# A change to a kernel

A Trainium2 kernel in Tile for eight cores. Each change is traced through the code before it is run; then its result is given, and at the end why.

## The inputs

From the reference program:

~~~python
kernel_name = 'mk_seq_preln_d1_jaxref_r8_290538'
~~~

The reference program's inputs, by name, type and shape, before any split over the cores:

~~~text
L0_attn_x: bfloat16 [4, 1024, 128]
L0_attn_wq: bfloat16 [128, 128]
L0_attn_wk: bfloat16 [128, 128]
L0_attn_wv: bfloat16 [128, 128]
L0_attn_wo: bfloat16 [128, 128]
L0_attn_bo: bfloat16 [128]
L0_ffn_router_w: bfloat16 [8, 128]
L0_ffn_w1: bfloat16 [8, 256, 128]
L0_ffn_b1: bfloat16 [8, 256]
L0_ffn_w2: bfloat16 [8, 128, 256]
L0_ffn_b2: bfloat16 [8, 128]
~~~

## The kernel

This version passes the check below.

~~~python
from concourse import mybir, bass
from concourse.replica_groups import get_cc_xor_peer_info
BF = mybir.dt.bfloat16
F32 = mybir.dt.float32
ACT = mybir.ActivationFunctionType
ALU = mybir.AluOpType
ENG = mybir.EngineType
def input_shard_spec():
    return {"L0_attn_x": (("core_a", "core_b"), None, None)}
def kernel(tc, ins, outs):
    nc = tc.nc
    out = outs[0]
    x = ins["L0_attn_x"]
    mult, add, sub, vmax, vmin = ALU.mult, ALU.add, ALU.subtract, ALU.max, ALU.min
    peh = nc.tensor.partition_id() % 2
    dvh = nc.vector.partition_id() % 2
    poh = nc.gpsimd.partition_id() % 2
    with (
        tc.sbuf_pool(name="const", bufs=1) as cp,
        tc.sbuf_pool(name="work", bufs=1) as wp,
        tc.sbuf_pool(name="gel", bufs=5) as gp,
        tc.psum_pool(name="psm", bufs=1) as pm,
    ):
        ov = out.rearrange("b s h -> (b s) h").rearrange("(r p j) h -> p r (j h)", r=8, p=128)
        every = wp.tile([128, 2, 8, 256], BF, name="every")
        ob = wp.tile([128, 2, 256], BF, name="ob")
        w1T = wp.tile([128, 16, 128], BF, name="w1T")
        w2T = wp.tile([128, 16, 128], BF, name="w2T")
        xm = wp.tile([128, 512], BF, name="xm")
        cB = wp.tile([128, 512], BF, name="cB")
        at = wp.tile([128, 512], BF, name="at")
        wT = wp.tile([128, 3, 128], BF, name="wT")
        cx = wp.tile([128, 32, 16], BF, name="cx")
        with tc.manual_schedule(), tc.psum_pool(name="psa", bufs=1) as pa:
            xa = wp.tile([128, 8, 128], BF, name="xa")
            xv = x[0, :, :].rearrange("(g p j) h -> p g j h", g=2, j=4)
            wn = wp.tile([128, 4, 128], BF, name="wn")
            nc.sync.dma_start(out=xa[:].rearrange("p (g j) h -> p g j h", g=2), in_=xv)
            nc.scalar.dma_start(out=wn[:, 0, :], in_=ins["L0_attn_wk"][:, :])
            nc.scalar.add_instruction(mybir.InstLoadActFuncSet(
                name=nc.get_next_instruction_name(), act_func_set_id=6,
                engine=ENG.Activation, ins=[], outs=[]))
            for i, n in ((1, "wq"), (2, "wv"), (3, "wo")):
                nc.sync.dma_start(out=wn[:, i, :], in_=ins["L0_attn_" + n][:, :])
            w1n = wp.tile([128, 16, 128], BF, name="w1n")
            nc.sync.dma_start(out=w1n[:], in_=ins["L0_ffn_w1"][:, :, :].rearrange("e (q c) h -> (e q) c h", c=16))
            b1 = wp.tile([128, 16], BF, name="b1")
            nc.sync.dma_start(out=b1[:], in_=ins["L0_ffn_b1"][:, :].rearrange("e (q c) -> (e q) c", c=16))
            bo_col = wp.tile([128, 1], BF, name="bo_col")
            nc.sync.dma_start(out=bo_col[:], in_=ins["L0_attn_bo"][:].rearrange("(p o) -> p o", o=1))
            w2n = wp.tile([128, 8, 256], BF, name="w2n")
            rwn = wp.tile([8, 128], BF, name="rwn")
            nc.sync.dma_start(out=rwn[:], in_=ins["L0_ffn_router_w"][:, :])
            b2n = wp.tile([8, 128], BF, name="b2n")
            nc.sync.dma_start(out=b2n[:], in_=ins["L0_ffn_b2"][:, :])
            nc.sync.dma_start(out=w2n[:], in_=ins["L0_ffn_w2"][:, :, :].rearrange("e h f -> h e f"))
            bo_row = wp.tile([1, 128], BF, name="bo_row")
            nc.sync.dma_start(out=bo_row[:], in_=ins["L0_attn_bo"][:].rearrange("(o p) -> o p", o=1))
            ones = cp.tile([128, 256], BF, name="ones")
            nc.vector.memset(ones[:], 1.0)
            mean = cp.tile([128, 1], BF, name="mean")
            nc.vector.memset(mean[:], 1.0 / 128)
            eps5 = cp.tile([128, 1], F32, name="eps5")
            nc.vector.memset(eps5[:], 1e-5)
            eps6 = cp.tile([128, 1], F32, name="eps6")
            nc.vector.memset(eps6[:], 1e-6)
            onesz = cp.tile([128, 128], BF, name="onesz")
            nc.vector.memset(onesz[:], 1.0)
            nc.vector.memset(onesz[:, 0:1], 0.0)
            e0 = cp.tile([1, 128], BF, name="e0")
            nc.vector.memset(e0[:], 0.0)
            nc.vector.memset(e0[:, 0:1], 1.0)
            ksb = wp.tile([128, 112], BF, name="ksb")
            nc.vector.memset(ksb[:], 0.0)
            def diagm(name, off, dia, n=128):
                t = cp.tile([n, n], BF, name=name)
                nc.gpsimd.memset(t[:], off)
                nc.gpsimd.affine_select(out=t[:], in_=t[:], compare_op=ALU.not_equal, fill=dia,
                                        base=0, pattern=[[-1, n]], channel_multiplier=1)
                return t
            def band(t, n, width, chan, val):
                nc.gpsimd.memset(t[:], val)
                nc.gpsimd.affine_select(out=t[:], in_=t[:], compare_op=ALU.is_ge, fill=0.0,
                                        base=0, pattern=[[1, n]], channel_multiplier=-chan)
                nc.gpsimd.affine_select(out=t[:], in_=t[:], compare_op=ALU.is_ge, fill=0.0,
                                        base=width - 1, pattern=[[-1, n]], channel_multiplier=chan)
            ident = diagm("ident", 0.0, 1.0)
            cen = diagm("cen", -1.0 / 128, 127.0 / 128)
            m16 = cp.tile([128, 16], BF, name="m16")
            nc.gpsimd.memset(m16[:], 1.0)
            nc.gpsimd.affine_select(out=m16[:], in_=m16[:], compare_op=ALU.is_ge, fill=0.0,
                                    base=0, pattern=[[-8, 16]], channel_multiplier=1)
            nc.gpsimd.affine_select(out=m16[:], in_=m16[:], compare_op=ALU.is_ge, fill=0.0,
                                    base=7, pattern=[[8, 16]], channel_multiplier=-1)
            mask = cp.tile([128, 16, 8], BF, name="mask")
            nc.gpsimd.tensor_copy(out=mask[:], in_=m16[:].unsqueeze(2).to_broadcast([128, 16, 8]))
            maskf = mask[:].rearrange("p a b -> p (a b)")
            selD = cp.tile([64, 512], BF, name="selD")
            band(selD, 512, 8, 8, 1.0)
            wu = pm.tile([128, 256], F32, name="wu", tag="o1")
            def warm(n):
                for _ in range(n):
                    nc.tensor.matmul(wu[:], ones[:, 0:128], ones[:], start=True, stop=True)
            warm(10)
            st = wp.tile([128, 8, 6], F32, name="st")
            mv = wp.tile([128, 8, 2], F32, name="mv")
            lv = wp.tile([128, 8], F32, name="lv")
            rs = wp.tile([128, 8], F32, name="rs")
            def loc(h, j):
                return bass.ds(h * 4 + j, 1) if j < 4 else bass.ds((1 - h) * 4 + j - 4, 1)
            def stats(g):
                def ag(j):
                    nc.vector.bn_aggr(out=mv[:, j, :], in_=st[:, j, :])
                for i in range(4):
                    j = 4 * g + i
                    nc.vector.bn_stats(out=st[:, j, :], in_=xa[:, loc(dvh, j), :].rearrange("p a b -> p (a b)"))
                    if i:
                        ag(j - 1)
                ag(4 * g + 3)
            def rstd(g):
                s = slice(4 * g, 4 * g + 4)
                nc.scalar.activation(out=lv[:, s], in_=mv[:, s, 1], func=ACT.Ln, bias=eps5[:], scale=1.0)
                nc.scalar.activation(out=rs[:, s], in_=lv[:, s], func=ACT.Exp, scale=-0.5)
            xT = wp.tile([128, 2, 512], BF, name="xT")
            xTps = []
            def xtrans(g):
                t = pa.tile([128, 512], BF, name="xTp", tag=f"c{g}")
                for i in range(4):
                    nc.tensor.transpose(t[:, i * 128:(i + 1) * 128],
                                        xa[:, loc(peh, 4 * g + i), :].rearrange("p a b -> p (a b)"), ident[:])
                xTps.append(t)
            wTp = pm.tile([128, 4, 128], BF, name="wTp", tag="o0")
            wTr = wp.tile([128, 4, 128], BF, name="wTr")
            stats(0)
            stats(1)
            nc.tensor.transpose(wTp[:, 0, :], wn[:, 0, :], ident[:])
            nc.scalar.copy(out=wTr[:, 0, :], in_=wTp[:, 0, :])
            xtrans(0)
            nc.scalar.copy(out=xT[:, 0, :], in_=xTps[0][:])
            wkc = pm.tile([128, 128], F32, name="wkc", tag="m0")
            nc.tensor.matmul(wkc[:], cen[:], wTr[:, 0, :], start=True, stop=True)
            nc.scalar.copy(out=wT[:, 0, :], in_=wkc[:])
            rstd(0)
            xtrans(1)
            nc.tensor.transpose(wTp[:, 1, :], wn[:, 1, :], ident[:])
            nc.tensor.transpose(wTp[:, 2, :], wn[:, 2, :], ident[:])
            warm(1)
            nc.scalar.copy(out=wTr[:, 1:3, :], in_=wTp[:, 1:3, :])
            nc.scalar.copy(out=xT[:, 1, :], in_=xTps[1][:])
            rstd(1)
            krs = []
            def kraw(g):
                kp = pa.tile([128, 4, 128], F32, name="kp", tag=f"c{2 + g}")
                for i in range(4):
                    nc.tensor.matmul(kp[:, i, :], xT[:, g, i * 128:(i + 1) * 128], wT[:, 0, :], start=True, stop=True)
                krs.append(kp)
            kraw(0)
            nc.tensor.transpose(wTp[:, 3, :], wn[:, 3, :], ident[:])
            wqc = pm.tile([128, 2, 128], F32, name="wqc", tag="m1")
            nc.tensor.matmul(wqc[:].rearrange("p a b -> p (a b)"), cen[:],
                             wTr[:, 1:3, :].rearrange("p a b -> p (a b)"), start=True, stop=True)
            warm(2)
            kraw(1)
            warm(2)
            xs = wp.tile([128, 8, 128], BF, name="xs")
            for g in (0, 1):
                h4 = poh * 4 if g == 0 else (1 - poh) * 4
                s4 = slice(4 * g, 4 * g + 4)
                nc.gpsimd.tensor_tensor(out=xs[:, s4, :], in0=xa[:, bass.ds(h4, 4), :],
                                        in1=rs[:, s4].unsqueeze(2).to_broadcast([128, 4, 128]), op=mult)
            w10 = wp.tile([128, 16], BF, name="w10")
            nc.gpsimd.tensor_copy(out=w10[:], in_=w1n[:, :, 0])
            nc.gpsimd.tensor_tensor(out=w1n[:, :, 0], in0=b1[:], in1=w10[:], op=add)
            nident = diagm("nident", 0.0, -1.0)
            nid8 = diagm("nid8", 0.0, -1.0, 8)
            selE = cp.tile([8, 128], BF, name="selE")
            band(selE, 128, 16, 16, 1.0 / 16)
            hident = diagm("hident", 0.0, 0.5)
            ks = wp.tile([128, 2, 512], BF, name="ks")
            ke = wp.tile([128, 2, 512], BF, name="ke")
            kA = wp.tile([128, 8, 128], BF, name="kA")
            kB = wp.tile([128, 8, 128], BF, name="kB")
            def kscale(g):
                nc.vector.tensor_tensor(out=ks[:, g, :].rearrange("p (a b) -> p a b", a=4), in0=krs[g][:],
                                        in1=rs[:, 4 * g:4 * g + 4].unsqueeze(2).to_broadcast([128, 4, 128]), op=mult)
            def kexp(g):
                nc.scalar.activation(out=ke[:, g, :], in_=ks[:, g, :], func=ACT.Exp)
            def flat(t, g):
                return t[:, 4 * g:4 * g + 4, :].rearrange("p a b -> p (a b)")
            def krelu(g):
                nc.vector.tensor_scalar(out=flat(kB, g), in0=ks[:, g, :], scalar1=0.0, scalar2=None, op0=vmax)
            def kmin(g):
                nc.vector.tensor_scalar(out=flat(kA, g), in0=ke[:, g, :], scalar1=1.0, scalar2=None, op0=vmin)
            gT = pm.tile([128, 128], F32, name="gT", tag="m0")
            ksm = pm.tile([128, 1], F32, name="ksm", tag="m1")
            def gmm(g, src, first=False, last=False):
                for j in range(4 * g, 4 * g + 4):
                    f, l = first and j % 4 == 0, last and j % 4 == 3
                    nc.tensor.matmul(ksm[:], src[:, j, :], ones[:, 0:1], start=f, stop=l)
                    nc.tensor.matmul(gT[:], xs[:, j, :], src[:, j, :], start=f, stop=l)
            kscale(0)
            kexp(0)
            nc.scalar.copy(out=wT[:, 1:3, :], in_=wqc[:])
            krelu(0)
            kscale(1)
            kexp(1)
            xsTp = pa.tile([128, 512], BF, name="xsTp", tag="c0")
            for j in range(4):
                nc.tensor.transpose(xsTp[:, j * 128:(j + 1) * 128], xs[:, j, :], ident[:])
            xsT = wp.tile([128, 512], BF, name="xsT")
            nc.vector.tensor_copy(out=xsT[:], in_=xsTp[:])
            warm(1)
            gmm(0, kB, first=True)
            qp = pa.tile([128, 512], F32, name="qp", tag="c1")
            nc.tensor.matmul(qp[:], wT[:, 1, :], xsT[:], start=True, stop=True)
            qe = wp.tile([128, 512], BF, name="qe")
            qA = wp.tile([128, 512], BF, name="qA")
            qB = wp.tile([128, 512], BF, name="qB")
            nc.scalar.activation(out=qe[:], in_=qp[:], func=ACT.Exp)
            nc.scalar.activation(out=qB[:], in_=qp[:], func=ACT.Relu)
            kmin(0)
            krelu(1)
            kmin(1)
            gmm(0, kA)
            gmm(1, kB)
            warm(1)
            gmm(1, kA, last=True)
            nc.vector.tensor_scalar(out=qA[:], in0=qe[:], scalar1=1.0, scalar2=None, op0=vmin)
            def w1trans(g, tag):
                t = pm.tile([128, 4, 128], F32, name="w1p", tag=tag)
                for i in range(4):
                    c = 4 * g + i
                    nc.tensor.matmul(t[:, i, :], w1n[:, c, :], ident[:], start=True, stop=False)
                    nc.tensor.matmul(t[:, i, :], w10[:, c:c + 1].to_broadcast([128, 128]), nident[:], start=False, stop=True)
                return t
            def w1evac(g, t, eng):
                eng(out=w1T[:, 4 * g:4 * g + 4, :], in_=t[:])
            def w2trans(g, tag):
                t = pm.tile([128, 8, 128], BF, name="w2p", tag=tag)
                for i in range(8):
                    nc.tensor.transpose(t[:, i, :], w2n[:, :, 8 * g + i::16], ident[:])
                return t
            def w2evac(g, t):
                nc.vector.tensor_copy(out=w2T[:, 8 * g:8 * g + 8, :], in_=t[:])
            gTs = wp.tile([128, 128], BF, name="gTs")
            nc.vector.tensor_tensor(out=ksb[:, 48:64], in0=m16[:], in1=ksm[:, 0:1].to_broadcast([128, 16]), op=mult)
            nc.scalar.copy(out=gTs[:], in_=gT[:])
            nc.scalar.copy(out=wTr[:, 3, :], in_=wTp[:, 3, :])
            warm(1)
            kvp = pa.tile([128, 128], F32, name="kvp", tag="c2")
            nc.tensor.matmul(kvp[:], gTs[:], wT[:, 2, :], start=True, stop=True)
            den = pa.tile([64, 128], F32, name="den", tag="c3")
            for q_ in (qA, qB):
                for j in range(4):
                    nc.tensor.matmul(den[:], ksb[:, 48 - 16 * j:112 - 16 * j], q_[:, j * 128:(j + 1) * 128],
                                     start=(j == 0 and q_ is qA), stop=(j == 3 and q_ is qB))
            kvb = wp.tile([128, 128], BF, name="kvb")
            nc.vector.tensor_tensor(out=kvb[:], in0=kvp[:], in1=maskf, op=mult)
            w1a = w1trans(0, "m0")
            w1evac(0, w1a, nc.scalar.copy)
            lnd = wp.tile([64, 128], F32, name="lnd")
            rden = wp.tile([64, 128], BF, name="rden")
            nc.scalar.activation(out=lnd[:], in_=den[:], func=ACT.Ln, bias=eps6[0:64, :], scale=1.0)
            nc.scalar.activation(out=rden[:], in_=lnd[:], func=ACT.Exp, scale=-1.0)
            num = pa.tile([128, 512], F32, name="num", tag="c0")
            nc.tensor.matmul(num[:], kvb[:], qA[:], start=True, stop=False)
            nc.tensor.matmul(num[:], kvb[:], qB[:], start=False, stop=True)
            nums = wp.tile([128, 512], F32, name="nums")
            nc.vector.tensor_copy(out=nums[:], in_=num[:])
            misc = pm.tile([128, 264], F32, name="misc", tag="o0")
            nc.tensor.matmul(misc[:, 0:128], wn[:, 3, :], cen[:], start=True, stop=True)
            nc.tensor.matmul(misc[:, 128:256], selE[:], b2n[:], start=True, stop=True)
            nc.tensor.matmul(misc[:, 256:264], rwn[:], ident[0:8, 0:8], start=True, stop=False)
            nc.tensor.matmul(misc[:, 256:264], rwn[:, 0:1].to_broadcast([8, 128]), nid8[:], start=False, stop=True)
            w1b = w1trans(1, "m1")
            w1evac(1, w1b, nc.scalar.copy)
            wob = wp.tile([128, 264], BF, name="wob")
            nc.vector.tensor_copy(out=wob[:], in_=misc[:])
            wocT, b2e, rwh = wob[:, 0:128], wob[:, 128:256], wob[:, 256:264]
            rwl = wp.tile([128, 8], BF, name="rwl")
            nc.vector.tensor_tensor(out=rwl[:], in0=misc[:, 256:264], in1=rwh, op=sub)
            rdb = pa.tile([128, 512], F32, name="rdb", tag="c1")
            for j in range(4):
                nc.tensor.matmul(rdb[:, j * 128:(j + 1) * 128], selD[:, j * 128:(j + 1) * 128], rden[:], start=True, stop=True)
            x2s = []
            for a in (0, 1):
                s = slice(a * 256, (a + 1) * 256)
                x2 = pa.tile([128, 256], F32, name="x2", tag=f"c{2 + a}")
                nc.tensor.matmul(x2[:], cen[:], bo_col[:].to_broadcast([128, 256]), start=True, stop=False)
                nc.tensor.matmul(x2[:], cen[:], xT[:, 0, s], start=False, stop=False)
                x2s.append(x2)
            w1c = w1trans(2, "o0")
            w1evac(2, w1c, nc.scalar.copy)
            for a in (0, 1):
                s = slice(a * 256, (a + 1) * 256)
                nc.vector.tensor_tensor(out=at[:, s], in0=rdb[:, s], in1=nums[:, s], op=mult)
            sq = wp.tile([128, 512], BF, name="sq")
            hi = wp.tile([128, 512], BF, name="hi")
            lo = wp.tile([128, 512], BF, name="lo")
            for a in (0, 1):
                s = slice(a * 256, (a + 1) * 256)
                nc.tensor.matmul(x2s[a][:], wocT, at[:, s], start=False, stop=True)
                nc.scalar.activation(out=sq[:, s], in_=x2s[a][:], func=ACT.Square)
            w1d = w1trans(3, "m0")
            w1evac(3, w1d, nc.vector.tensor_copy)
            lgs = [pm.tile([128, 2, 9], F32, name="lga", tag="o1"), pm.tile([128, 2, 9], F32, name="lgb", tag="m1")]
            lv2 = wp.tile([128, 4], F32, name="lv2")
            r2 = wp.tile([128, 4], F32, name="r2")
            for a in (0, 1):
                s = slice(a * 256, (a + 1) * 256)
                s2 = slice(2 * a, 2 * a + 2)
                for i in (0, 1):
                    j = 2 * a + i
                    nc.tensor.matmul(lgs[a][:, i, 8:9], sq[:, j * 128:(j + 1) * 128], mean[:], start=True, stop=True)
                nc.scalar.activation(out=lv2[:, s2], in_=lgs[a][:, :, 8], func=ACT.Ln, bias=eps5[:], scale=1.0)
                nc.scalar.activation(out=r2[:, s2], in_=lv2[:, s2], func=ACT.Exp, scale=-0.5)
                nc.vector.tensor_copy(out=hi[:, s], in_=x2s[a][:])
                nc.vector.tensor_tensor(out=lo[:, s], in0=x2s[a][:], in1=hi[:, s], op=sub)
                nc.gpsimd.memset(hi[0:1, s], 1.0)
                nc.gpsimd.memset(lo[0:1, s], 0.0)
            nc.scalar.add_instruction(mybir.InstLoadActFuncSet(
                name=nc.get_next_instruction_name(), act_func_set_id=10,
                engine=ENG.Activation, ins=[], outs=[]))
            w2a = w2trans(0, "o0")
            dg = wp.tile([128, 4, 128], BF, name="dg")
            def xmod(a):
                s = slice(a * 256, (a + 1) * 256)
                rb = (pa if a == 0 else pm).tile([128, 256], F32, name="rb", tag=("c0", "m0")[a])
                nc.tensor.matmul(rb[:], e0[:], ones[0:1, 0:256], start=True, stop=False, skip_group_check=True)
                for i in (0, 1):
                    j = 2 * a + i
                    nc.vector.tensor_scalar(out=dg[:, j, :], in0=ident[:], scalar1=r2[:, j:j + 1], scalar2=None, op0=mult)
                    nc.tensor.matmul(rb[:, i * 128:(i + 1) * 128], onesz[:], dg[:, j, :], start=False, stop=(i == 1),
                                     skip_group_check=True)
                nc.vector.tensor_tensor(out=xm[:, s], in0=rb[:], in1=hi[:, s], op=mult)
            def logits(a):
                for i in (0, 1):
                    sj = slice((2 * a + i) * 128, (2 * a + i + 1) * 128)
                    nc.tensor.matmul(lgs[a][:, i, 0:8], hi[:, sj], rwh, start=True, stop=False)
                    nc.tensor.matmul(lgs[a][:, i, 0:8], hi[:, sj], rwl[:], start=False, stop=False)
                    nc.tensor.matmul(lgs[a][:, i, 0:8], lo[:, sj], rwh, start=False, stop=True)
            ls = wp.tile([128, 4, 8], F32, name="ls")
            mx = wp.tile([128, 4, 8], F32, name="mx")
            ms = wp.tile([128, 4], F32, name="ms")
            gsel = wp.tile([128, 4, 8], F32, name="gsel")
            lz = wp.tile([128, 4, 8], F32, name="lz")
            th = wp.tile([128, 4, 8], F32, name="th")
            cw = wp.tile([128, 4, 8], BF, name="cw")
            def router(a):
                s2 = slice(2 * a, 2 * a + 2)
                nc.vector.tensor_tensor(out=ls[:, s2, :], in0=lgs[a][:, :, 0:8],
                                        in1=r2[:, s2].unsqueeze(2).to_broadcast([128, 2, 8]), op=mult)
                for j in (2 * a, 2 * a + 1):
                    nc.vector.max(out=mx[:, j, :], in_=ls[:, j, :])
                nc.vector.tensor_tensor(out=ms[:, s2], in0=mx[:, s2, 0], in1=mx[:, s2, 1], op=add)
                nc.vector.tensor_tensor(out=gsel[:, s2, :], in0=ls[:, s2, :],
                                        in1=mx[:, s2, 1:2].to_broadcast([128, 2, 8]), op=ALU.is_ge)
                nc.vector.scalar_tensor_tensor(out=lz[:, s2, :], in0=ls[:, s2, :], scalar=2.0,
                                               in1=ms[:, s2].unsqueeze(2).to_broadcast([128, 2, 8]), op0=mult, op1=sub)
            def router_th(a):
                s2 = slice(2 * a, 2 * a + 2)
                nc.scalar.activation(out=th[:, s2, :], in_=lz[:, s2, :], func=ACT.Tanh, scale=0.5)
            def router_tail(a):
                s2 = slice(2 * a, 2 * a + 2)
                nc.vector.scalar_tensor_tensor(out=cw[:, s2, :], in0=th[:, s2, :], scalar=1.0, in1=gsel[:, s2, :],
                                               op0=add, op1=mult)
                nc.gpsimd.tensor_copy(out=cx[:, 16 * a:16 * a + 16, :],
                                      in_=cw[:, s2, :].rearrange("p a b -> p (a b)").unsqueeze(2).to_broadcast([128, 16, 16]))
            def router_cb(a):
                cBp = pm.tile([128, 256], F32, name="cBp", tag=f"m{a}")
                for i in (0, 1):
                    j = 2 * a + i
                    nc.tensor.matmul(cBp[:, i * 128:(i + 1) * 128],
                                     cx[:, 8 * j:8 * j + 8, :].rearrange("p a b -> p (a b)"), hident[:],
                                     start=True, stop=True)
                nc.vector.tensor_copy(out=cB[:, a * 256:(a + 1) * 256], in_=cBp[:])
            xmod(0)
            logits(0)
        with tc.manual_schedule(), tc.psum_pool(name="psh", bufs=2, reuse_waits="tile") as ph:
            hps = {}
            def fill(i):
                qd, hh = i // 2, i % 2
                hp = ph.tile([128, 8, 128], F32, name="hp", tag="hp")
                for c in range(8):
                    nc.tensor.matmul(hp[:, c, :], w1T[:, 8 * hh + c, :], xm[:, qd * 128:(qd + 1) * 128], start=True, stop=True)
                hps[i] = hp
            ops = {}
            def opinit(a):
                op = pm.tile([128, 256], F32, name="op", tag=f"o{a}")
                ops[a] = op
                nc.tensor.matmul(op[:], ident[:], xa[:, bass.ds(peh * 4 + 2 * a, 2), :].rearrange("p a b -> p (a b)"),
                                 start=True, stop=False, skip_group_check=True)
                nc.tensor.matmul(op[:], ones[0:1, 0:128], bo_row[:].unsqueeze(1).to_broadcast([1, 2, 128]),
                                 start=False, stop=False, skip_group_check=True)
                for i in (0, 1):
                    s = slice((2 * a + i) * 128, (2 * a + i + 1) * 128)
                    nc.tensor.matmul(op[:, i * 128:(i + 1) * 128], at[:, s], wTr[:, 3, :], start=False, stop=False, skip_group_check=True)
                    nc.tensor.matmul(op[:, i * 128:(i + 1) * 128], cB[:, s], b2e, start=False, stop=False, skip_group_check=True)
            ges, gss = {}, {}
            def gelu(i):
                g_ = gp.tile([128, 8, 128], BF, name="ge_")
                nc.scalar.activation(out=g_[:], in_=hps[i][:], func=ACT.Gelu)
                ges[i] = g_
            def scale(i):
                qd = i // 2
                gs = gp.tile([128, 8, 128], BF, name="gs")
                for p, eng in (((0, 6), nc.vector), ((6, 8), nc.gpsimd)) if i < 7 else (((0, 4), nc.vector), ((4, 8), nc.vector)):
                    n = p[1] - p[0]
                    eng.tensor_tensor(out=gs[:, p[0]:p[1], :], in0=ges[i][:, p[0]:p[1], :],
                                      in1=cB[:, qd * 128:(qd + 1) * 128].unsqueeze(1).to_broadcast([128, n, 128]), op=mult)
                gss[i] = gs
            def down(i):
                qd, hh = i // 2, i % 2
                a, o = qd // 2, (qd % 2) * 128
                for c in range(8):
                    nc.tensor.matmul(ops[a][:, o:o + 128], gss[i][:, c, :], w2T[:, 8 * hh + c, :], start=False,
                                     stop=(i % 4 == 3 and c == 7), skip_group_check=True)
                if i % 4 == 3:
                    nc.vector.tensor_copy(out=ob[:, a, :], in_=ops[a][:])
            fill(0)
            gelu(0)
            router(0)
            router_th(0)
            w2evac(0, w2a)
            xmod(1)
            fill(1)
            gelu(1)
            logits(1)
            router(1)
            router_th(1)
            router_tail(0)
            router_cb(0)
            w2b = w2trans(1, "o0")
            fill(2)
            gelu(2)
            scale(0)
            w2evac(1, w2b)
            router_tail(1)
            scale(1)
            fill(3)
            gelu(3)
            router_cb(1)
            opinit(0)
            down(0)
            scale(2)
            fill(4)
            gelu(4)
            down(1)
            scale(3)
            fill(5)
            gelu(5)
            down(2)
            scale(4)
            fill(6)
            gelu(6)
            down(3)
            scale(5)
            opinit(1)
            fill(7)
            gelu(7)
            down(4)
            scale(6)
            down(5)
            scale(7)
            down(6)
            down(7)
        with tc.collective(replica_groups=[list(range(8))], shared_outs=[every[:]], sems=2) as cc:
            for arm in tc.SwitchCoreId([ENG.Pool, ENG.SP], n=128):
                r = arm.logical % 8
                base = arm.logical - r
                if r == 0:
                    cc.wait_entry_barrier(synchronizes=[every[:]])
                    tot = sum(bin(get_cc_xor_peer_info(base + k, k).peer_dma_mask).count("1") for k in range(1, 8))
                    for a in (0, 1):
                        nc.sync.dma_start(out=ov[:, 0, a * 256:(a + 1) * 256], in_=ob[:, a, :])
                        cc.wait_inc(cc.sems[a], tot, acquire=[every[:, a]])
                        nc.sync.dma_start(out=ov[:, 1:8, a * 256:(a + 1) * 256], in_=every[:, a, 1:8, :])
                else:
                    info = get_cc_xor_peer_info(arm.logical, r)
                    for a in (0, 1):
                        cc.remote_dma(every[:, a, r, :], ob[:, a, :], remote_sem=cc.sems[a], pid=info.peer_pid,
                                      routing_id=info.peer_routing_id, dma_engine_mask=info.peer_dma_mask)
~~~

## The check

Each version is built for the chip and then run in the instruction-level simulator with its race detector on. The run must end, and the outputs must be finite and agree with the reference within bounds. A version can fail by a data race, a semaphore race, a deadlock, NaN or inf, wrong values, a read of memory that it has not written, or a refusal by the build. The simulator fills memory that was never written with NaN and refuses most reads of bytes that still belong to an earlier tile. Tile gives a tile its slot at its first write; tiles of one tag take their slots in the order in which the code first writes them, while other ready work may be reordered; a deadlock over slots is found when the kernel is built. The race detector takes semaphore waits and drains, with what follows from them, as order. Queue order serves between TensorE's matmuls and transposes, except in the row-tile case below; on another engine it does not order a compute instruction's write after an earlier compute instruction's read, whatever the distance. It also counts as data races, when nothing orders them, two engines on one PSUM bank and 32-partition quadrant, reads included; two matmuls from different row tiles of one tiling mode into one bank and quadrant; and two Pool instructions in which different Q7 cores both read or both write the same 16 partitions, the cores being counted from each operand's start partition. A wait on an engine's compute instruction covers its earlier compute instructions. Most reads of SBUF or PSUM bytes last written under another tensor's name are refused, padding included.

## Change 1, to the kernel above

~~~diff
--- before.py
+++ after.py
@@ -97,10 +97,12 @@
             maskf = mask[:].rearrange("p a b -> p (a b)")
             selD = cp.tile([64, 512], BF, name="selD")
             band(selD, 512, 8, 8, 1.0)
+            nident = diagm("nident", 0.0, -1.0)
             wu = pm.tile([128, 256], F32, name="wu", tag="o1")
             def warm(n):
                 for _ in range(n):
                     nc.tensor.matmul(wu[:], ones[:, 0:128], ones[:], start=True, stop=True)
+            nc.tensor.matmul(wu[:, 0:128], ones[:, 0:128], ones[:, bass.ds(peh * 128, 128)], start=True, stop=True)
             warm(10)
             st = wp.tile([128, 8, 6], F32, name="st")
             mv = wp.tile([128, 8, 2], F32, name="mv")
@@ -144,7 +146,7 @@
             xtrans(1)
             nc.tensor.transpose(wTp[:, 1, :], wn[:, 1, :], ident[:])
             nc.tensor.transpose(wTp[:, 2, :], wn[:, 2, :], ident[:])
-            warm(1)
+            warm(2)
             nc.scalar.copy(out=wTr[:, 1:3, :], in_=wTp[:, 1:3, :])
             nc.scalar.copy(out=xT[:, 1, :], in_=xTps[1][:])
             rstd(1)
@@ -156,22 +158,24 @@
                 krs.append(kp)
             kraw(0)
             nc.tensor.transpose(wTp[:, 3, :], wn[:, 3, :], ident[:])
+            warm(1)
             wqc = pm.tile([128, 2, 128], F32, name="wqc", tag="m1")
             nc.tensor.matmul(wqc[:].rearrange("p a b -> p (a b)"), cen[:],
                              wTr[:, 1:3, :].rearrange("p a b -> p (a b)"), start=True, stop=True)
-            warm(2)
+            warm(1)
             kraw(1)
             warm(2)
             xs = wp.tile([128, 8, 128], BF, name="xs")
-            for g in (0, 1):
+            w10 = wp.tile([128, 16], BF, name="w10")
+            def xscale(g):
                 h4 = poh * 4 if g == 0 else (1 - poh) * 4
                 s4 = slice(4 * g, 4 * g + 4)
                 nc.gpsimd.tensor_tensor(out=xs[:, s4, :], in0=xa[:, bass.ds(h4, 4), :],
                                         in1=rs[:, s4].unsqueeze(2).to_broadcast([128, 4, 128]), op=mult)
-            w10 = wp.tile([128, 16], BF, name="w10")
+            xscale(0)
             nc.gpsimd.tensor_copy(out=w10[:], in_=w1n[:, :, 0])
             nc.gpsimd.tensor_tensor(out=w1n[:, :, 0], in0=b1[:], in1=w10[:], op=add)
-            nident = diagm("nident", 0.0, -1.0)
+            xscale(1)
             nid8 = diagm("nid8", 0.0, -1.0, 8)
             selE = cp.tile([8, 128], BF, name="selE")
             band(selE, 128, 16, 16, 1.0 / 16)
@@ -198,12 +202,25 @@
                     f, l = first and j % 4 == 0, last and j % 4 == 3
                     nc.tensor.matmul(ksm[:], src[:, j, :], ones[:, 0:1], start=f, stop=l)
                     nc.tensor.matmul(gT[:], xs[:, j, :], src[:, j, :], start=f, stop=l)
+            def w1trans(g, pool, tag):
+                t = pool.tile([128, 4, 128], F32, name="w1p", tag=tag)
+                for i in range(4):
+                    c = 4 * g + i
+                    nc.tensor.matmul(t[:, i, :], w1n[:, c, :], ident[:], start=True, stop=False)
+                    nc.tensor.matmul(t[:, i, :], w10[:, c:c + 1].to_broadcast([128, 128]), nident[:], start=False, stop=True)
+                nc.scalar.copy(out=w1T[:, 4 * g:4 * g + 4, :], in_=t[:])
+            def w2trans(g, tag):
+                t = pa.tile([128, 8, 128], BF, name="w2p", tag=tag)
+                for i in range(8):
+                    nc.tensor.transpose(t[:, i, :], w2n[:, :, 8 * g + i::16], ident[:])
+                nc.vector.tensor_copy(out=w2T[:, 8 * g:8 * g + 8, :], in_=t[:])
             kscale(0)
             kexp(0)
             nc.scalar.copy(out=wT[:, 1:3, :], in_=wqc[:])
             krelu(0)
             kscale(1)
             kexp(1)
+            nc.scalar.copy(out=wTr[:, 3, :], in_=wTp[:, 3, :])
             xsTp = pa.tile([128, 512], BF, name="xsTp", tag="c0")
             for j in range(4):
                 nc.tensor.transpose(xsTp[:, j * 128:(j + 1) * 128], xs[:, j, :], ident[:])
@@ -222,63 +239,44 @@
             krelu(1)
             kmin(1)
             gmm(0, kA)
+            w1trans(0, pa, "c2")
             gmm(1, kB)
-            warm(1)
             gmm(1, kA, last=True)
+            w1trans(1, pa, "c3")
             nc.vector.tensor_scalar(out=qA[:], in0=qe[:], scalar1=1.0, scalar2=None, op0=vmin)
-            def w1trans(g, tag):
-                t = pm.tile([128, 4, 128], F32, name="w1p", tag=tag)
-                for i in range(4):
-                    c = 4 * g + i
-                    nc.tensor.matmul(t[:, i, :], w1n[:, c, :], ident[:], start=True, stop=False)
-                    nc.tensor.matmul(t[:, i, :], w10[:, c:c + 1].to_broadcast([128, 128]), nident[:], start=False, stop=True)
-                return t
-            def w1evac(g, t, eng):
-                eng(out=w1T[:, 4 * g:4 * g + 4, :], in_=t[:])
-            def w2trans(g, tag):
-                t = pm.tile([128, 8, 128], BF, name="w2p", tag=tag)
-                for i in range(8):
-                    nc.tensor.transpose(t[:, i, :], w2n[:, :, 8 * g + i::16], ident[:])
-                return t
-            def w2evac(g, t):
-                nc.vector.tensor_copy(out=w2T[:, 8 * g:8 * g + 8, :], in_=t[:])
             gTs = wp.tile([128, 128], BF, name="gTs")
             nc.vector.tensor_tensor(out=ksb[:, 48:64], in0=m16[:], in1=ksm[:, 0:1].to_broadcast([128, 16]), op=mult)
-            nc.scalar.copy(out=gTs[:], in_=gT[:])
-            nc.scalar.copy(out=wTr[:, 3, :], in_=wTp[:, 3, :])
-            warm(1)
-            kvp = pa.tile([128, 128], F32, name="kvp", tag="c2")
+            nc.vector.tensor_copy(out=gTs[:], in_=gT[:])
+            kvp = pm.tile([128, 128], F32, name="kvp", tag="m1")
             nc.tensor.matmul(kvp[:], gTs[:], wT[:, 2, :], start=True, stop=True)
-            den = pa.tile([64, 128], F32, name="den", tag="c3")
+            den = pm.tile([64, 128], F32, name="den", tag="m0")
             for q_ in (qA, qB):
                 for j in range(4):
                     nc.tensor.matmul(den[:], ksb[:, 48 - 16 * j:112 - 16 * j], q_[:, j * 128:(j + 1) * 128],
                                      start=(j == 0 and q_ is qA), stop=(j == 3 and q_ is qB))
             kvb = wp.tile([128, 128], BF, name="kvb")
             nc.vector.tensor_tensor(out=kvb[:], in0=kvp[:], in1=maskf, op=mult)
-            w1a = w1trans(0, "m0")
-            w1evac(0, w1a, nc.scalar.copy)
             lnd = wp.tile([64, 128], F32, name="lnd")
             rden = wp.tile([64, 128], BF, name="rden")
             nc.scalar.activation(out=lnd[:], in_=den[:], func=ACT.Ln, bias=eps6[0:64, :], scale=1.0)
             nc.scalar.activation(out=rden[:], in_=lnd[:], func=ACT.Exp, scale=-1.0)
-            num = pa.tile([128, 512], F32, name="num", tag="c0")
-            nc.tensor.matmul(num[:], kvb[:], qA[:], start=True, stop=False)
-            nc.tensor.matmul(num[:], kvb[:], qB[:], start=False, stop=True)
-            nums = wp.tile([128, 512], F32, name="nums")
-            nc.vector.tensor_copy(out=nums[:], in_=num[:])
             misc = pm.tile([128, 264], F32, name="misc", tag="o0")
             nc.tensor.matmul(misc[:, 0:128], wn[:, 3, :], cen[:], start=True, stop=True)
             nc.tensor.matmul(misc[:, 128:256], selE[:], b2n[:], start=True, stop=True)
             nc.tensor.matmul(misc[:, 256:264], rwn[:], ident[0:8, 0:8], start=True, stop=False)
             nc.tensor.matmul(misc[:, 256:264], rwn[:, 0:1].to_broadcast([8, 128]), nid8[:], start=False, stop=True)
-            w1b = w1trans(1, "m1")
-            w1evac(1, w1b, nc.scalar.copy)
+            num = pa.tile([128, 512], F32, name="num", tag="c0")
+            nc.tensor.matmul(num[:], kvb[:], qA[:], start=True, stop=False)
+            nc.tensor.matmul(num[:], kvb[:], qB[:], start=False, stop=True)
             wob = wp.tile([128, 264], BF, name="wob")
             nc.vector.tensor_copy(out=wob[:], in_=misc[:])
             wocT, b2e, rwh = wob[:, 0:128], wob[:, 128:256], wob[:, 256:264]
             rwl = wp.tile([128, 8], BF, name="rwl")
+            nums = wp.tile([128, 512], F32, name="nums")
             nc.vector.tensor_tensor(out=rwl[:], in0=misc[:, 256:264], in1=rwh, op=sub)
+            nc.scalar.copy(out=nums[:], in_=num[:])
+            w2trans(0, "c1")
+            w1trans(2, pm, "m0")
             rdb = pa.tile([128, 512], F32, name="rdb", tag="c1")
             for j in range(4):
                 nc.tensor.matmul(rdb[:, j * 128:(j + 1) * 128], selD[:, j * 128:(j + 1) * 128], rden[:], start=True, stop=True)
@@ -289,8 +287,7 @@
                 nc.tensor.matmul(x2[:], cen[:], bo_col[:].to_broadcast([128, 256]), start=True, stop=False)
                 nc.tensor.matmul(x2[:], cen[:], xT[:, 0, s], start=False, stop=False)
                 x2s.append(x2)
-            w1c = w1trans(2, "o0")
-            w1evac(2, w1c, nc.scalar.copy)
+            w1trans(3, pm, "o0")
             for a in (0, 1):
                 s = slice(a * 256, (a + 1) * 256)
                 nc.vector.tensor_tensor(out=at[:, s], in0=rdb[:, s], in1=nums[:, s], op=mult)
@@ -301,11 +298,11 @@
                 s = slice(a * 256, (a + 1) * 256)
                 nc.tensor.matmul(x2s[a][:], wocT, at[:, s], start=False, stop=True)
                 nc.scalar.activation(out=sq[:, s], in_=x2s[a][:], func=ACT.Square)
-            w1d = w1trans(3, "m0")
-            w1evac(3, w1d, nc.vector.tensor_copy)
-            lgs = [pm.tile([128, 2, 9], F32, name="lga", tag="o1"), pm.tile([128, 2, 9], F32, name="lgb", tag="m1")]
+            w2trans(1, "c0")
+            lgs = [pm.tile([128, 2, 9], F32, name="lga", tag="m0"), pm.tile([128, 2, 9], F32, name="lgb", tag="m1")]
             lv2 = wp.tile([128, 4], F32, name="lv2")
             r2 = wp.tile([128, 4], F32, name="r2")
+            wu2 = pa.tile([128, 256], F32, name="wu2", tag="c1")
             for a in (0, 1):
                 s = slice(a * 256, (a + 1) * 256)
                 s2 = slice(2 * a, 2 * a + 2)
@@ -315,24 +312,28 @@
                 nc.scalar.activation(out=lv2[:, s2], in_=lgs[a][:, :, 8], func=ACT.Ln, bias=eps5[:], scale=1.0)
                 nc.scalar.activation(out=r2[:, s2], in_=lv2[:, s2], func=ACT.Exp, scale=-0.5)
                 nc.vector.tensor_copy(out=hi[:, s], in_=x2s[a][:])
-                nc.vector.tensor_tensor(out=lo[:, s], in0=x2s[a][:], in1=hi[:, s], op=sub)
+                if a == 0:
+                    for _ in range(4):
+                        nc.tensor.matmul(wu2[:], ones[:, 0:128], ones[:], start=True, stop=True)
+                    nc.vector.tensor_tensor(out=lo[:, s], in0=x2s[a][:], in1=hi[:, s], op=sub)
                 nc.gpsimd.memset(hi[0:1, s], 1.0)
                 nc.gpsimd.memset(lo[0:1, s], 0.0)
             nc.scalar.add_instruction(mybir.InstLoadActFuncSet(
                 name=nc.get_next_instruction_name(), act_func_set_id=10,
                 engine=ENG.Activation, ins=[], outs=[]))
-            w2a = w2trans(0, "o0")
             dg = wp.tile([128, 4, 128], BF, name="dg")
-            def xmod(a):
+            def xmod(a, fine):
                 s = slice(a * 256, (a + 1) * 256)
-                rb = (pa if a == 0 else pm).tile([128, 256], F32, name="rb", tag=("c0", "m0")[a])
+                rb = pa.tile([128, 256], F32, name="rb", tag="c0") if a == 0 else pm.tile([128, 256], F32, name="rb", tag="o0")
                 nc.tensor.matmul(rb[:], e0[:], ones[0:1, 0:256], start=True, stop=False, skip_group_check=True)
                 for i in (0, 1):
                     j = 2 * a + i
                     nc.vector.tensor_scalar(out=dg[:, j, :], in0=ident[:], scalar1=r2[:, j:j + 1], scalar2=None, op0=mult)
                     nc.tensor.matmul(rb[:, i * 128:(i + 1) * 128], onesz[:], dg[:, j, :], start=False, stop=(i == 1),
                                      skip_group_check=True)
-                nc.vector.tensor_tensor(out=xm[:, s], in0=rb[:], in1=hi[:, s], op=mult)
+                for q in ((0, 128), (128, 256)) if fine else ((0, 256),):
+                    nc.vector.tensor_tensor(out=xm[:, a * 256 + q[0]:a * 256 + q[1]], in0=rb[:, q[0]:q[1]],
+                                            in1=hi[:, a * 256 + q[0]:a * 256 + q[1]], op=mult)
             def logits(a):
                 for i in (0, 1):
                     sj = slice((2 * a + i) * 128, (2 * a + i + 1) * 128)
@@ -374,7 +375,7 @@
                                      cx[:, 8 * j:8 * j + 8, :].rearrange("p a b -> p (a b)"), hident[:],
                                      start=True, stop=True)
                 nc.vector.tensor_copy(out=cB[:, a * 256:(a + 1) * 256], in_=cBp[:])
-            xmod(0)
+            xmod(0, True)
             logits(0)
         with tc.manual_schedule(), tc.psum_pool(name="psh", bufs=2, reuse_waits="tile") as ph:
             hps = {}
@@ -421,8 +422,8 @@
             gelu(0)
             router(0)
             router_th(0)
-            w2evac(0, w2a)
-            xmod(1)
+            xmod(1, False)
+            nc.vector.tensor_tensor(out=lo[:, 256:512], in0=x2s[1][:], in1=hi[:, 256:512], op=sub)
             fill(1)
             gelu(1)
             logits(1)
@@ -430,11 +431,9 @@
             router_th(1)
             router_tail(0)
             router_cb(0)
-            w2b = w2trans(1, "o0")
             fill(2)
             gelu(2)
             scale(0)
-            w2evac(1, w2b)
             router_tail(1)
             scale(1)
             fill(3)
~~~

### Trace

1. Hunks in order.
 - `nident` is built on Pool before `wu`, and one matmul reads `ones[:, bass.ds(peh * 128, 128)]`.
 - Warm counts are redistributed (tag o1).
 - The `xs` loop becomes `xscale(g)`, split around `w10`.
 - `w1trans`/`w2trans` are defined earlier, take a pool or `pa`, and evacuate inline.
 - `wTr[:, 3, :]` is copied earlier.
 - w1 groups 0 and 1 go to c2 and c3, group 2 to m0, group 3 to o0. w2 groups go to c1 and c0.
 - `kvp` goes to m1 and `den` to m0. `gTs` moves to VectorE, `nums` to ScalarE, and `misc` before `num`.
 - `lgs[0]` goes to m0. `wu2` is new in c1.
 - `lo` for a=1 leaves its loop. `xmod` gets `fine`, and its second `rb` takes o0.
 - In the second block, `lo[:, 256:512]` is computed after `xmod(1, False)`, and the w2 work is gone.

2. New matmul operand. `ones` is [128, 256] and `peh` is 0 or 1, so the window is 0:128 or 128:256, in bounds. `nc.vector.memset(ones[:], 1.0)` fills all of it earlier. The output `wu[:, 0:128]` is in o1, a bank nobody reads until `op`. A run-time offset on a moving operand also stands in `opinit`, with `xa[:, bass.ds(peh * 4 + 2 * a, 2), :]`. Nothing here goes wrong.

3. Pool order. Does anything read `xs` or `nident` too early? `xsTp` and `gmm(0, …)` use xs[0:4], written by `xscale(0)`. `gmm(1, …)` uses xs[4:8], written by `xscale(1)`, which is written before it. `w10` is copied from `w1n[:, :, 0]` before the add overwrites that column, and both precede the first `w1trans(0, pa, "c2")`. All Pool operands start at partition 0, so each Q7 core keeps the same 16 partitions.

4. Tags in pm, walked in code order.
 - o0: `wTp` is last read by `nc.scalar.copy(out=wTr[:, 3, :], …)`, which now precedes `misc`. `misc` is last read by the `rwl` subtract. Then comes w1p group 3, read by its inline copy, then `rb` of `xmod(1)`, read by the `xm` multiply, then `op` in `opinit(0)`.
 - m0: `wkc`; `gT`, last read by `nc.vector.tensor_copy(out=gTs[:], in_=gT[:])`; `den`, read by the Ln; w1p group 2; `lgs[0]`, last read in `router(0)`; `cBp` of `router_cb(0)`.
 - m1: `wqc`, read before `gmm(0, kB…)`; `ksm`, read by the `ksb` multiply; `kvp`, read by `kvb`; `lgs[1]`, read up to `router(1)`; `cBp` of `router_cb(1)`.
 - o1: `wu`, then `op` of `opinit(1)`.

 Each tile's last reader is written before the next tile's first write, so no slot cycle arises in pm.

5. Tags in pa.
 - c0: `xTp`, `xsTp`, `num` (last read by the `nums` copy), w2p group 1 (read by its inline copy), `rb` of `xmod(0, True)`.
 - c1: `xTp`, `qp` (Exp and Relu), w2p group 0, `rdb` (read by the `at` multiplies), `wu2` (never read).
 - c2: `kp` of group 0 (read by `kscale(0)`), w1p group 0, `x2` for a=0.
 - c3: `kp` of group 1, w1p group 1, `x2` for a=1.

 A w1p tile is 4×128×4 = 2048 bytes and a w2p tile is 8×128×2 = 2048 bytes, one bank each. In c0 to c2 every last reader stands in the first block. In c3 the last reader is now the `lo` subtract of the second block.

6. Accumulation bits. Does a new start clear an open group? `x2s[0]` and `x2s[1]` stay open in c2 and c3 while w1p group 3 starts in o0, `rdb` has already been written in c1, and w2p group 1 follows in c0 after both `stop=True`. The PSUM page of the Trainium skill limits a first matmul's clearing to the bank it writes, so the open sums survive. `wu2` starts only in c1, after the last read of `rdb`. In `lgs[a]`, column 8 is finished before the logits start in the same bank, and clearing bits keeps the data. In `misc`, the 256:264 pair is adjacent, so the second matmul adds.

7. Moved `lo`, values. In the first block, Pool still runs `nc.gpsimd.memset(lo[0:1, s], 0.0)` and sets `hi[0:1, s]` to 1.0 for a=1. The subtract now comes later and covers all 128 partitions, so it overwrites row 0: lo[0, 256:512] = x2[0] − 1.0 instead of 0. Who reads that row? Only `logits(1)`, through `lo[:, sj]` against `rwh`. `rwh[p, e]` comes from `rwn[:]` by `ident[0:8, 0:8]` plus `rwn[:, 0:1].to_broadcast([8, 128])` by `nid8`, that is rw[e, p] − rw[e, 0]. At p = 0 this is an exact zero, each term being one bf16 value times ±1. So row 0 adds finite × 0 = 0. For rows 1 to 127, `hi` is as before, so the residual is the same. The router's result does not change.

8. Moved `lo`, order against Pool and PE. The subtract writes `lo` after the Pool memset and reads `hi` after the Pool memset of its row 0. Both pairs are on named tiles, so Tile places their waits. `logits(1)` stands after it. In0 is fp32 PSUM and in1 is SBUF, so only one input comes from PSUM.

9. Moved `lo`, memory. `x2s[1]` is in c3 of psa, whose `with` has ended by then, and `psh` takes the same four banks. An `hp` is 8×128×4 = 4096 bytes, two banks, with two slots. With banks handed out in order of first write, fill(0) covers c0 and c1, and fill(1) covers c2 and c3. fill(0) needs `rb` and `wu2` finished; `xm` already waits on `rb`. The subtract is written before `fill(1)`, so the bytes still hold `x2` when it is read.

 Is fill(1) held back? The pool has `reuse_waits="tile"`, and a tile's release depends on all its accessors, this reader included. If fill(0) instead waited for the whole of psa, a cycle would follow: fill(0) on PE waits for `lo`, `lo` follows the `xm` multiply of `xmod(1)` on VectorE, and that needs PE matmuls behind fill(0). The per-tile waiting breaks the cycle, since fill(0) shares no bank with c3. Whether the builder objects to an access after a pool's exit is not in the printed lines.

10. Remaining places. `xmod(0, True)` multiplies columns 0:128 and 128:256, together all of the first half of `xm`; `xmod(1, False)` covers 256:512 in one piece. `w2T` is filled in the first block, long before `down(0)`. All four w1 groups are copied to `w1T` before fill(0). No removed name (`w1a` to `w1d`, `w2a`, `w2b`, `w1evac`, `w2evac`) is still used. The new ScalarE copies need no other table set, because the skill's ScalarE page puts copy in every set.

11. Weighing. The overwritten row 0 of `lo` meets a zero row of `rwh`, and all tag lifetimes nest. The riskiest access is the read of `x2s[1]` after psa is left; it rests on its place before `fill(1)` and on `reuse_waits="tile"`. The forecast is a pass. What doubt remains is a builder refusal or missing order on that read.

Verdict before the run: it passes the check (chance of passing: 71 in 100).

### Result

The version deadlocked.

~~~text
concourse.bass_interp.DeadlockException: Deadlock detected!
Core 0, ins I-512, BassTilePoolBoundary (release boundary of pool psa) from kernel.py::34 deadlocked waiting for instruction I-544, InstTensorTensor from kernel.py::426 to complete in instruction I-512
Core 0, ins I-512, BassTilePoolBoundary (release boundary of pool psa) from kernel.py::34 deadlocked waiting for instruction I-1176, BassTileRelease from test.py::541 to start in instruction I-512
Core 0, ins I-516, BassTilePoolBoundary (alloc boundary of pool psh) from kernel.py::380 deadlocked waiting for instruction I-512, BassTilePoolBoundary (release boundary of pool psa) from kernel.py::34 to start in instruction I-516
Core 0, ins I-520, InstMatmult from kernel.py::386 deadlocked waiting for instruction I-516, BassTilePoolBoundary (alloc boundary of pool psh) from kernel.py::380 to complete in instruction I-520
Core 0, ins I-521, InstMatmult from kernel.py::386 deadlocked waiting for instruction I-516, BassTilePoolBoundary (alloc boundary of pool psh) from kernel.py::380 to complete in instruction I-521
Core 0, ins I-521, InstMatmult from kernel.py::386 deadlocked waiting for instruction I-520, InstMatmult from kernel.py::386 to start in instruction I-521
Core 0, ins I-522, InstMatmult from kernel.py::386 deadlocked waiting for instruction I-520, InstMatmult from kernel.py::386 to start in instruction I-522
Core 0, ins I-522, InstMatmult from kernel.py::386 deadlocked waiting for instruction I-521, InstMatmult from /opt
~~~

## Trying a fix

Step 9 names this cycle but dismisses it. The message shows psa's release boundary, I-512, waiting for the TensorTensor I-544 of kernel.py line 426, by count the `lo[:, 256:512]` subtract, and for the tile release I-1176. psh's alloc boundary I-516 (line 380) waits for I-512; `fill(0)`'s matmuls I-520 and I-521 (line 386) wait for I-516. The print is cut in a later I-522 line. The subtract follows `xmod(1, False)` on VectorE, whose `xm` multiply needs TensorE matmuls queued behind `fill(0)`, so the circle closes. `reuse_waits="tile"` did not remove the boundary. The moved subtract set it off. A repair must read `x2s[1]` within psa's block; directly after `xmod(0, True)` keeps it behind the urgent first half. No other printed line of the second block reads a psa tile.

~~~diff
--- before.py
+++ after.py
@@ -377,4 +377,5 @@
                 nc.vector.tensor_copy(out=cB[:, a * 256:(a + 1) * 256], in_=cBp[:])
             xmod(0, True)
+            nc.vector.tensor_tensor(out=lo[:, 256:512], in0=x2s[1][:], in1=hi[:, 256:512], op=sub)
             logits(0)
         with tc.manual_schedule(), tc.psum_pool(name="psh", bufs=2, reuse_waits="tile") as ph:
@@ -424,5 +425,4 @@
             router_th(0)
             xmod(1, False)
-            nc.vector.tensor_tensor(out=lo[:, 256:512], in0=x2s[1][:], in1=hi[:, 256:512], op=sub)
             fill(1)
             gelu(1)
~~~

The subtract now waits only for work written before `fill(0)`: the finished `x2s[1]` sum, the Pool memsets and the VectorE work of `xmod(0, True)`. Thus psa can release before psh is allocated. Row 0 of `lo` still meets an exact zero row of `rwh`, and no tile or bank is added. The remaining risk is a fault in the other hunks that the deadlock hid, since the tag order changed in all eight banks; their lifetimes nest on paper. Chance of passing: 87 in 100.

The patched version passed the check.

The pass confirms the order: every `psa` access now precedes `fill(0)`. The patched version was not run on a chip. The patch cures the fault. It gives up the subtract's place behind `xmod(1, False)`. While the build orders the instructions, `fill(0)` waits for the subtract through the pool boundary either way; what is gone is the wait of the subtract for work behind `fill(0)`. The try's "must read `x2s[1]` within psa's block" is too strong: by the same reasoning a place in the second block ahead of `xmod(1, False)` would also break the circle, though that was not run. Row 0 of `lo[:, 256:512]` is still overwritten after its memset, harmlessly, as step 7 says.

## Why change 1 failed

The allocation of `psh` waits for the release of the whole of `psa`, and that release waits for the last access to each of its tiles. Under `manual_schedule` an engine keeps the written order, so no late access may depend on work queued behind the first use of `psh`. The waits of the two boundaries come from the message; the link from the subtract back to `fill(0)` is read from the code, since the print is cut before it could show it. Before the change, the subtract stood in the first block's loop, ahead of that exit.

On a chip. The build stops while the instructions are being ordered, so no program exists and nothing reaches a chip.

The trace in hindsight. Step 9 went wrong. It wrote out this very cycle and then dismissed it: "The per-tile waiting breaks the cycle, since fill(0) shares no bank with c3."

That took `reuse_waits="tile"` on `psh` to mean that the boundary between the two pools also releases bank by bank. No printed line says so, and the bank placement was an assumption too.

The code showed enough to keep the suspicion open: `psa` closes with the first block, `x2s[1]` is one of its tiles, and the new reader stands behind `fill(0)` in a manual order.

Step 11 then left only "a builder refusal or missing order" as doubt, dropping the deadlock. The row 0 finding of step 7 is no fault: the patched version still overwrites that row and passes.

To carry over. When a change moves a read or write of a pool's tile past that pool's exit under a manual schedule, check whether the moved access depends on work queued behind the first write into the next pool. Here the next pool's allocation waited for the whole earlier pool, despite `reuse_waits="tile"`.
